# A change to a kernel

A Trainium2 kernel in Tile for eight cores. Each change is traced through the code before it is run; then its result is given, and at the end why.

## The inputs

From the reference program:

~~~python
kernel_name = 'mk_conv_attn_hybrid_d2_conv_nhwc512_r2_369eb1'
~~~

The reference program's inputs, by name, type and shape, before any split over the cores:

~~~text
x: bfloat16 [8, 32, 32, 256]
L0_conv_w_qkv: bfloat16 [256, 768]
L0_conv_q_gamma: bfloat16 [32]
L0_conv_q_beta: bfloat16 [32]
L0_conv_k_gamma: bfloat16 [32]
L0_conv_k_beta: bfloat16 [32]
L1_attn_w_qkv: bfloat16 [768, 256]
L1_attn_w_agg: bfloat16 [256, 256]
L1_attn_b_agg: bfloat16 [256]
L1_ffn_gate_weight: bfloat16 [1, 256, 8]
L1_ffn_experts: bfloat16 [8, 256, 256]
~~~

## The kernel

This version passes the check below. Parts that the changes do not touch are left out, as marked.

~~~python
import contextlib
import ml_dtypes
import numpy as np
import concourse.bass as bass
from concourse import mybir
from concourse.libnrt import get_dma_mask_from_physical, logical_to_physical_core_id
from concourse.libnrt import PhysicalAddress
F32 = mybir.dt.float32
BF = mybir.dt.bfloat16
I32 = mybir.dt.int32
ALU = mybir.AluOpType
ACT = mybir.ActivationFunctionType
AX = mybir.AxisListType
def input_shard_spec():
    return {"x": (("core_a", "core_b", "hbm"), None, None, None)}
def ub(ap, axis, n):
    a = ap.unsqueeze(axis)
    shape = list(a.shape)
    shape[axis] = n
    return a.broadcast_to(shape)
def flat(ap):
    return ap.rearrange("p a b -> p (a b)")
def kernel(tc, ins, outs):
# ... lines 24 to 32 left out
    eidx_np = np.tile(np.arange(1, 9, dtype=np.float32)[None, None, :], (128, 8, 1)).reshape(128, 64)
    pm = np.stack([(np.arange(128) // 32) % 2 == 0, (np.arange(128) // 32) % 2 == 1], axis=1)
# ... lines 35 to 42 left out
    NR, RC = 5, 15
# ... lines 44 to 58 left out
    cand_np = np.tile(cand_np.reshape(1, -1), (128, 1))
    edge_np = np.tile(edge_np.reshape(1, -1), (128, 1)).astype(np.float32)
# ... lines 61 to 65 left out
    with contextlib.ExitStack() as st:
        cp = st.enter_context(tc.tile_pool(name="cp", bufs=1))
        wk = st.enter_context(tc.tile_pool(name="wk", bufs=2))
        ep = st.enter_context(tc.tile_pool(name="ep", bufs=3))
        sgp = st.enter_context(tc.tile_pool(name="sgp", bufs=3))
        V, S, P, T = nc.vector, nc.scalar, nc.gpsimd, nc.tensor
        pid = nc.sync.partition_id()
        x_sb = cp.tile([128, 8, 256], BF, name="x_sb")
        xv = x_in.rearrange("b h w c -> (b h w c)").rearrange("(p t c) -> p t c", p=128, t=8)
        cb = cp.tile([128, 398], BF, name="cb")
# ... lines 76 to 79 left out
        w0 = cp.tile([128, 2, 768], BF, name="w0")
        nc.sync.dma_start(out=w0[:], in_=ins["L0_conv_w_qkv"].rearrange("(k p) e -> p k e", p=128))
        cf = cp.tile([128, 450], F32, name="cf")
        nc.sync.dma_start(out=cf[:], in_=cf_d[:, :])
        ident = cb[:, 0:128]
# ... lines 85 to 90 left out
        ident_f = cf[:, 320:448]
# ... lines 92 to 94 left out
        gb4 = cp.tile([4, 4, 32], BF, name="gb4")
        for i, k in enumerate(["L0_conv_q_gamma", "L0_conv_q_beta", "L0_conv_k_gamma", "L0_conv_k_beta"]):
            nc.sync.dma_start(out=gb4[i : i + 1, 0, :], in_=ins[k].rearrange("(o p) -> o p", o=1))
        w1n = cp.tile([128, 6, 256], BF, name="w1n")
        wan = cp.tile([128, 2, 256], BF, name="wan")
# ... lines 100 to 103 left out
        bagg = cp.tile([128, 256], BF, name="bagg")
        nc.sync.dma_start(out=bagg[:], in_=ins["L1_attn_b_agg"][:].partition_broadcast(128))
        gw = cp.tile([128, 2, 8], BF, name="gw")
        nc.sync.dma_start(out=gw[:], in_=ins["L1_ffn_gate_weight"].rearrange("o (k p) e -> p (o k) e", p=128))
        wx = cp.tile([128, 2, 8, 256], BF, name="wx")
# ... lines 109 to 111 left out
        cg = cp.tile([128, NR * RC * 8 + 1024], BF, name="cg")
        nc.sync.dma_start(out=cg[:], in_=cg_d[:, :])
        edge = cp.tile([128, NR * RC * 8], F32, name="edge")
        nc.sync.dma_start(out=edge[:], in_=ed_d[:, :])
        warm = cp.tile([128, 512], BF, name="warm")
        V.memset(warm[:], 0.0)
        e5 = cp.tile([128, 1], F32, name="e5")
        V.memset(e5[:], 1e-5)
        ones_bf = cp.tile([128, 128], BF, name="ones_bf")
        V.memset(ones_bf[:], 1.0)
        vaug = cp.tile([128, 8, 8, 64], BF, name="vaug")
        P.memset(vaug[:, :, :, 32:64], 1.0)
        x1b = cp.tile([128, 8, 256], F32, name="x1b")
        zt = [cp.tile([128, 2, 512], BF, name=f"zt{h}") for h in range(2)]
        w1t = cp.tile([128, 2, 768], BF, name="w1t")
        wat = cp.tile([128, 2, 256], BF, name="wat")
        qt = [[cp.tile([128, 512], BF, name=f"qt{g}{h}") for h in range(2)] for g in range(2)]
        kz = [[[cp.tile([128, 512], BF, name=f"kz{g}{par}{h}") for h in range(2)] for par in range(2)] for g in range(2)]
        def rstd(dst, var, scale=1.0):
            S.activation(out=dst, in_=var, func=ACT.Ln, bias=e5[:], scale=scale)
            S.activation(out=dst, in_=dst, func=ACT.Exp, scale=-0.5)
        lt = st.enter_context(tc.tile_pool(name="lt", bufs=1))
        ps = st.enter_context(tc.tile_pool(name="ps", bufs=2, space=bass.MemoryType.PSUM))
        po = st.enter_context(tc.tile_pool(name="po", bufs=2, space=bass.MemoryType.PSUM))
        pm = st.enter_context(tc.tile_pool(name="pm", bufs=2, space=bass.MemoryType.PSUM))
        def misc(shape, dt, name):
            return pm.tile(shape, dt, name=name, tag="m")
        if True:
            pre = lt
            turn = [0]
            def b1(shape, dt, name):
                turn[0] ^= 1
                if turn[0]:
                    return po.tile(shape, dt, name=name, tag="o")
                return misc(shape, dt, name)
            def b2(shape, dt, name):
                return ps.tile(shape, dt, name=name, tag="s")
            def gp_pad(alloc):
                pad = alloc([128, 512], F32, "pad")
                return pad[:]
            wps = b2([128, 2, 512], F32, "wps")
            def warmup(n, rhs=None, into=None):
                rhs = warm[:] if rhs is None else rhs
                into = wps[:, 0, :] if into is None else into
                for i in range(n):
                    T.matmul(into[:, 0 : rhs.shape[1]], lhsT=warm[:, 0:128], rhs=rhs, start=True, stop=True)
# ... lines 158 to 161 left out
            bst = cp.tile([128, 2, 6], F32, name="bst")
            gm0 = cp.tile([128, 2], F32, name="gm0")
            gm1 = cp.tile([128, 2, 2], F32, name="gm1")
            for h in range(2):
# ... lines 166 to 169 left out
                junk = wk.tile([128, 512], BF, name="junk")
                S.activation(out=junk[:], in_=xp[1][h][:], func=ACT.Square, scale=1.0 / 32, accum_out=gm1[:, h, 1:2])
                junk2 = wk.tile([128, 512], BF, name="junk")
# ... lines 173 to 175 left out
            w0t = pre.tile([128, 4, 256], BF, name="w0t", tag="w0t")
            w0c = pre.tile([128, 2, 512], BF, name="w0c", tag="w0c")
# ... lines 178 to 200 left out
            gs = cp.tile([128, 2, 2], F32, name="gs")
            V.tensor_copy(out=gs[:], in_=gp)
            gvar = cp.tile([128, 2], F32, name="gvar")
# ... lines 204 to 206 left out
            grs = cp.tile([128, 2], F32, name="grs")
            rstd(grs[:], gvar[:])
            gnb = cp.tile([128, 2], F32, name="gnb")
# ... lines 210 to 212 left out
            xn = [[pre.tile([128, 512], BF, name=f"xn{k}{h}") for h in range(2)] for k in range(2)]
# ... lines 214 to 224 left out
            gbf = cp.tile([128, 4], F32, name="gbf")
            V.tensor_copy(out=gbf[:], in_=gbp[:])
            mgk = cp.tile([128, 128], F32, name="mgk")
            P.tensor_scalar(out=mgk[:], in0=blkm, scalar1=gbf[:, 2:3], scalar2=None, op0=ALU.mult)
            mbk = cp.tile([128, 128], F32, name="mbk")
            P.tensor_scalar(out=mbk[:], in0=blkm, scalar1=gbf[:, 3:4], scalar2=None, op0=ALU.mult)
            bqb = cp.tile([128, 128], BF, name="bqb")
            P.tensor_scalar(out=bqb[:], in0=ones_bf[:], scalar1=gbf[:, 1:2], scalar2=None, op0=ALU.mult)
            vv = pre.tile([128, 8, 256], BF, name="vv", tag="E1")
            kr = pre.tile([128, 8, 256], BF, name="kr", tag="E0")
            qc = pre.tile([128, 2, 1024], BF, name="qc", tag="E2")
            ks = pre.tile([128, 2, 1024], BF, name="ks", tag="K")
            def by_channel(c0, h):
                pp = b1([128, 512], F32, "qp")
                for k in range(2):
                    T.matmul(pp[:], lhsT=w0c[:, k, c0 : c0 + 128], rhs=xn[k][h][:], start=k == 0, stop=k == 1)
                return pp
            for h in range(2):
                for g in range(2):
                    pp = by_channel(256 + 128 * g, h)
                    S.activation(out=ks[:, g, 512 * h : 512 * h + 512], in_=pp[:], func=ACT.Square)
            def variances(dst, sq):
                vp_ = b1([128, 8, 8], F32, "vp_")
                for t in range(8):
                    for g in range(2):
                        T.matmul(vp_[:, t, 4 * g : 4 * g + 4], lhsT=sq[:, g, 128 * t : 128 * t + 128], rhs=hmask, start=True, stop=True)
                rstd(dst[:], vp_[:])
            def kv_half(h, c0, w):
                pp = b2([128, 4, 256], F32, "kvp")
                for j in range(4):
                    for k in range(2):
                        T.matmul(pp[:, j, :], lhsT=xn[k][h][:, 128 * j : 128 * j + 128], rhs=w[:, k, c0 : c0 + 256], start=k == 0, stop=k == 1)
                return pp
            def v_half(h):
                pp = kv_half(h, 512, w0)
                if h == 0:
                    V.tensor_copy(out=vv[:, 0:4, :], in_=pp[:])
                else:
                    S.activation(out=vv[:, 4:8, :], in_=pp[:], func=ACT.Copy)
            def k_half(h):
                pp = kv_half(h, 256, w0c)
                for tp in range(2):
                    sl = slice(4 * h + 2 * tp, 4 * h + 2 * tp + 2)
                    V.tensor_tensor(
                        out=kr[:, sl, :].rearrange("p t (h d) -> p t h d", d=32),
                        in0=pp[:, 2 * tp : 2 * tp + 2, :].rearrange("p t (h d) -> p t h d", d=32),
                        in1=ub(krs[:, sl, :], 3, 32),
                        op=ALU.mult,
                    )
            qpp = {}
            def q_a(g, h):
                pp = by_channel(128 * g, h)
                sq = wk.tile([128, 512], BF, name="sq")
                S.activation(out=sq[:], in_=pp[:], func=ACT.Square)
                qpp[g, h] = (pp, sq)
            def q_b(g, h):
                pp, sq = qpp[g, h]
                vb = b1([128, 512], F32, "vb")
                T.matmul(vb[:], lhsT=hblk, rhs=sq[:], start=True, stop=True)
                rq = wk.tile([128, 512], F32, name="rq")
                rstd(rq[:], vb[:])
                V.tensor_tensor(out=qc[:, g, 512 * h : 512 * h + 512], in0=pp[:], in1=rq[:], op=ALU.mult)
            krs = cp.tile([128, 8, 8], F32, name="krs")
            v_half(0)
            variances(krs, ks)
            q_a(0, 0)
            k_half(0)
            k_half(1)
            q_a(1, 0)
            v_half(1)
            q_b(0, 0)
            dp = b2([128, 2, 128], F32, "dp")
            for g in range(2):
                for t in range(8):
                    T.matmul(dp[:, g, :], lhsT=kr[:, t, 128 * g : 128 * g + 128], rhs=vv[:, t, 128 * g : 128 * g + 128], start=t == 0, stop=t == 7)
            sv = b2([128, 256], F32, "sv")
            for t in range(8):
                T.matmul(sv[:], lhsT=ones_bf[:], rhs=vv[:, t, :], start=t == 0, stop=t == 7)
            q_b(1, 0)
            q_a(0, 1)
            bd = cp.tile([128, 2, 128], BF, name="bd")
            bdf = cp.tile([128, 2, 128], F32, name="bdf")
            V.tensor_tensor(out=bdf[:], in0=dp[:], in1=ub(mgk[:], 1, 2), op=ALU.mult)
            svm = cp.tile([128, 2, 128], F32, name="svm")
            V.tensor_tensor(out=svm[:], in0=sv[:].rearrange("p (g e) -> p g e", g=2), in1=ub(mbk[:], 1, 2), op=ALU.mult)
            V.tensor_tensor(out=bd[:], in0=bdf[:], in1=svm[:], op=ALU.add)
            bdq = cp.tile([128, 2, 128], BF, name="bdq")
            V.tensor_scalar(out=bdq[:], in0=bd[:], scalar1=gbf[:, 0:1], scalar2=None, op0=ALU.mult)
            q_a(1, 1)
            x1 = pre.tile([128, 8, 256], F32, name="x1", tag="X")
            z1 = pre.tile([128, 8, 256], BF, name="z1")
            st1 = cp.tile([128, 8, 6], F32, name="st1")
            mv1 = cp.tile([128, 8, 2], F32, name="mv1")
            rs1 = cp.tile([128, 8], F32, name="rs1")
            nm1 = cp.tile([128, 8], F32, name="nm1")
            oxs = {}
            def out_mm(t):
                if t % 2 == 0:
                    oxs[t // 2] = b2([128, 2, 256], F32, "ox") if t < 4 else po.tile([128, 2, 256], F32, name="ox", tag="o")
                ox = oxs[t // 2][:, t % 2, :]
                for g in range(2):
                    gsl = slice(128 * g, 128 * g + 128)
                    T.matmul(ox[:, gsl], lhsT=ident, rhs=x_sb[:, t, gsl], start=True, stop=False)
                    T.matmul(ox[:, gsl], lhsT=bqb[:], rhs=bd[:, g, :], start=False, stop=False)
                    T.matmul(ox[:, gsl], lhsT=qc[:, g, 128 * t : 128 * t + 128], rhs=bdq[:, g, :], start=False, stop=True)
            def norm1(h, src):
                sl = slice(4 * h, 4 * h + 4)
                for t in range(4 * h, 4 * h + 4):
                    V.bn_stats(out=st1[:, t, :], in_=src(t))
                for t in range(4 * h, 4 * h + 4):
                    V.bn_aggr(out=mv1[:, t, :], in_=st1[:, t, :])
                rstd(rs1[:, sl], mv1[:, sl, 1])
                by_act = (4, 5) if h else (2, 3)
                lo = by_act[0]
                V.scalar_tensor_tensor(out=nm1[:, lo : lo + 2], in0=mv1[:, lo : lo + 2, 0], scalar=-1.0, in1=rs1[:, lo : lo + 2], op0=ALU.mult, op1=ALU.mult)
                for t in range(4 * h, 4 * h + 4):
                    if t in by_act and h == 0:
                        S.activation(out=z1[:, t, :], in_=src(t), func=ACT.Identity, scale=rs1[:, t : t + 1], bias=nm1[:, t : t + 1])
                    else:
                        V.tensor_scalar(out=z1[:, t, :], in0=src(t), scalar1=mv1[:, t, 0:1], scalar2=rs1[:, t : t + 1], op0=ALU.subtract, op1=ALU.mult)
            def keep(tp):
                sl = slice(2 * tp, 2 * tp + 2)
                S.activation(out=x1[:, sl, :], in_=oxs[tp][:], func=ACT.Copy)
                P.tensor_tensor(out=x1b[:, sl, :], in0=x1[:, sl, :], in1=ub(bagg[:], 1, 2), op=ALU.add)
            def proj(b, h, pp=None, ks=(0, 1)):
                pp = misc([128, 512], F32, "pp") if pp is None else pp
                for k in ks:
                    T.matmul(pp[:], lhsT=w1t[:, k, 128 * b : 128 * b + 128], rhs=zt[h][:, k, :], start=k == 0, stop=k == 1)
                return pp
            def in_two(i, out_fn, g, h, eng):
                held = []
                hooks[i].append(lambda: held.append(proj((2 if out_fn is k_out else 0) + g, h, ks=(0,))))
                hooks[i + 1].append(lambda: out_fn(g, h, eng, held[0]))
            def q_out(g, h, eng, pp=None):
                pp = proj(g, h, pp, (0, 1) if pp is None else (1,))
                if eng is S:
                    S.activation(out=qt[g][h][:], in_=pp[:], func=ACT.Copy)
                else:
                    V.tensor_copy(out=qt[g][h][:], in_=pp[:])
            def k_out(g, h, engs, pp=None):
                pp = proj(2 + g, h, pp, (0, 1) if pp is None else (1,))
                for par in range(2):
                    if engs[par] is S:
                        S.activation(out=kz[g][par][h][:], in_=pp[:], func=ACT.Copy, scale=pmask[:, par : par + 1])
                    else:
                        V.tensor_scalar(out=kz[g][par][h][:], in0=pp[:], scalar1=pmask[:, par : par + 1], scalar2=None, op0=ALU.mult)
            def v_step(tp, js=(0, 1), held=[None]):
                if 0 in js:
                    held[0] = misc([128, 2, 256], F32, "vp")
                vp = held[0]
                for j in js:
                    t = 2 * tp + j
                    for k in range(2):
                        T.matmul(vp[:, j, :], lhsT=zt[t // 4][:, k, 128 * (t % 4) : 128 * (t % 4) + 128], rhs=w1t[:, k, 512:768], start=k == 0, stop=k == 1)
                if 1 not in js:
                    return
                V.tensor_copy(out=vaug[:, 2 * tp : 2 * tp + 2, :, 0:32], in_=vp[:].rearrange("p t (h d) -> p t h d", d=32))
            def turn1(h, eng):
                zp = misc([128, 2, 512], BF, "zp")
                for j in range(4):
                    for k in range(2):
                        T.transpose(out=zp[:, k, 128 * j : 128 * j + 128], in_=z1[:, 4 * h + j, 128 * k : 128 * k + 128], identity=ident)
                if eng is S:
                    S.activation(out=zt[h][:], in_=zp[:], func=ACT.Copy)
                else:
                    V.tensor_copy(out=zt[h][:], in_=zp[:])
            q_b(0, 1)
            for t in range(4):
                out_mm(t)
            norm1(0, lambda t: oxs[t // 2][:, t % 2, :])
            q_b(1, 1)
            for t in range(4, 8):
                out_mm(t)
            wq = misc([128, 512], F32, "pad")
            warmup(3, into=wq[:])
            turn1(0, V)
            keep(2)
            keep(3)
            warmup(2, into=wq[:])
            q_out(0, 0, S)
            k_out(0, 0, (S, V))
            keep(0)
            keep(1)
            v_step(0)
            v_step(1)
            norm1(1, lambda t: x1[:, t, :])
            man.__exit__(None, None, None)
        sat = [cp.tile([128, 2, 512], BF, name=f"sat{h}") for h in range(2)]
        x2 = lt.tile([128, 8, 256], F32, name="x2", tag="X")
        z2 = lt.tile([128, 8, 256], BF, name="z2", tag="K")
        st2 = cp.tile([128, 8, 6], F32, name="st2")
        mv2 = cp.tile([128, 8, 2], F32, name="mv2")
        rs2 = cp.tile([128, 8], F32, name="rs2")
        nm2 = cp.tile([128, 8], F32, name="nm2")
        z2t = [cp.tile([128, 2, 512], BF, name=f"z2t{h}") for h in range(2)]
        yy = lt.tile([128, 8, 8, 256], BF, name="yy")
        kk = cp.tile([128, 8, 8], F32, name="kk")
        kx = cp.tile([128, 8, 8, 8], BF, name="kx")
        xh = lt.tile([128, 4, 256], BF, name="xh", tag="w0t")
        xl = lt.tile([128, 4, 256], BF, name="xl", tag="w0c")
# ... lines 425 to 427 left out
        def scores(qh, g, pr, kt):
            sp = ps.tile([128, 2, 512], F32, name="sp", tag="s")
            for j in range(2):
                r = 64 * j
                T.matmul(
                    sp[:, j, :],
                    lhsT=kz[g][pr][kt // 4][r : r + 64, 128 * (kt % 4) : 128 * (kt % 4) + 128],
                    rhs=qt[g][qh][r : r + 64, :],
                    start=True,
                    stop=True,
                    tile_position=(r, 0),
                )
            return sp
        steps = [(0, 0, pr, kt) for kh in range(2) for pr in range(2) for kt in range(4 * kh, 4 * kh + 4)]
        steps += [(qh, g, pr, kt) for qh in range(2) for g in range(2) for pr in range(2) for kt in range(8) if (qh, g) != (0, 0)]
        hooks = [[] for _ in range(80)]
        def normalise(qh, g, pr, ov, later=lambda n, f: f()):
            sf = sgp.tile([128, 512], F32, name="sf")
            V.tensor_copy(out=sf[:], in_=ov[:])
            sg = wk.tile([128, 512], BF, name="sg")
            V.tensor_copy(out=sg[:], in_=sf[:])
            def sums():
# ... lines 450 to 452 left out
                rc = wk.tile([128, 4, 2], F32, name="rc")
                V.reciprocal(out=rc[:], in_=dn[:])
                rx = wk.tile([128, 8, 64], BF, name="rx")
                V.tensor_copy(out=rx[:], in_=ub(flat(rc[:]), 2, 64))
                def spread():
                    rb = misc([128, 512], F32, "rb")
                    for o in range(4):
                        T.matmul(rb[:, 128 * o : 128 * o + 128], lhsT=flat(rx[:, 2 * o : 2 * o + 2, :]), rhs=ident, start=True, stop=True)
                    for j in range(2):
                        r = 32 * (pr + 2 * j)
                        V.tensor_tensor(out=sat[qh][r : r + 32, g, :], in0=rb[64 * j : 64 * j + 32, :], in1=sf[64 * j : 64 * j + 32, :], op=ALU.mult)
# ... lines 464 to 466 left out
        def attention():
            sps = [scores(*steps[0]), scores(*steps[1])]
            for i in range(64):
                if i < 64:
                    qh, g, pr, kt = steps[i]
                    if kt == 0:
                        ov = po.tile([128, 512], F32, name="ov", tag="o")
                        ovs[qh, g, pr] = ov
                    ov = ovs[qh, g, pr]
                    e = ep.tile([128, 2, 512], BF, name="e")
                    S.activation(out=e[:], in_=sps.pop(0)[:], func=ACT.Exp, scale=inv_s)
                    if i + 2 < 64:
                        sps.append(scores(*steps[i + 2]))
                    for j in range(2):
                        h = 4 * g + pr + 2 * j
                        T.matmul(ov[64 * j : 64 * j + 64, :], lhsT=vaug[:, kt, h, :], rhs=e[:, j, :], start=kt == 0, stop=kt == 7, tile_position=(0, 64 * j))
                    if kt == 7 and i < 63:
                        normalise(qh, g, pr, ov, lambda n, f, i=i: hooks[i + n].append(f))
                for f in hooks[i]:
                    f()
        def agg(tp, js=(0, 1), held=[None]):
            if 0 in js:
                held[0] = misc([128, 2, 256], F32, "ap_")
            ap_ = held[0]
            t0 = 2 * tp
            for j in js:
                o = 128 * (2 * tp + j)
                for g in range(2):
                    T.matmul(ap_[:, j, :], lhsT=sat[0][:, g, o : o + 128], rhs=wat[:, g, :], start=g == 0, stop=g == 1)
            if 1 not in js:
                return
            sl = slice(t0, t0 + 2)
            V.tensor_tensor(out=x2[:, sl, :], in0=ap_[:], in1=x1b[:, sl, :], op=ALU.add)
            for t in (t0, t0 + 1):
                V.bn_stats(out=st2[:, t, :], in_=x2[:, t, :])
            for t in (t0, t0 + 1):
                V.bn_aggr(out=mv2[:, t, :], in_=st2[:, t, :])
        def norm2():
            rstd(rs2[:, 0:4], mv2[:, 0:4, 1])
            for t in range(4):
                V.tensor_scalar(out=z2[:, t, :], in0=x2[:, t, :], scalar1=mv2[:, t, 0:1], scalar2=rs2[:, t : t + 1], op0=ALU.subtract, op1=ALU.mult)
        aps = []
        def residual(tp):
            ap_ = misc([128, 2, 256], F32, "ap_")
            aps.append(ap_)
            for i, part in enumerate((xh, xl)):
                T.matmul(flat(ap_[:]), lhsT=ident, rhs=flat(part[:, 2 * tp : 2 * tp + 2, :]), start=i == 0, stop=False)
        def tail():
            ov = ovs[1, 1, 1]
            sf = sgp.tile([128, 512], F32, name="sf")
            sg = wk.tile([128, 512], BF, name="sg")
            rx = wk.tile([128, 8, 64], BF, name="rx")
            half = [slice(256 * tp, 256 * tp + 256) for tp in range(2)]
            for tp in range(2):
                residual(tp)
            for q in half:
                V.tensor_copy(out=sf[:, q], in_=ov[:, q])
                V.tensor_copy(out=sg[:, q], in_=sf[:, q])
            busy(1)
            for tp in range(2):
                dn = small([128, 2, 2], F32, "dn")
                for o in range(2):
                    T.matmul(dn[:, o, :], lhsT=sg[:, 256 * tp + 128 * o : 256 * tp + 128 * o + 128], rhs=sel2, start=True, stop=True)
                rc = wk.tile([128, 2, 2], F32, name="rc")
                V.reciprocal(out=rc[:], in_=dn[:])
                V.tensor_copy(out=rx[:, 4 * tp : 4 * tp + 4, :], in_=ub(flat(rc[:]), 2, 64))
            busy(1)
            for tp in range(2):
                rb = small([128, 256], F32, "rb")
                for o in range(2):
                    i = 2 * (2 * tp + o)
                    T.matmul(rb[:, 128 * o : 128 * o + 128], lhsT=flat(rx[:, i : i + 2, :]), rhs=ident, start=True, stop=True)
                for j in range(2):
                    r = 32 * (1 + 2 * j)
                    V.tensor_tensor(out=sat[1][r : r + 32, 1, half[tp]], in0=rb[64 * j : 64 * j + 32, :], in1=sf[64 * j : 64 * j + 32, half[tp]], op=ALU.mult)
            for tp in range(2):
                for j in range(2):
                    o = 128 * (2 * tp + j)
                    T.matmul(aps[tp][:, j, :], lhsT=sat[1][:, 0, o : o + 128], rhs=wat[:, 0, :], start=False, stop=False)
            busy(1)
            for tp in range(2):
                for j in range(2):
                    o = 128 * (2 * tp + j)
                    T.matmul(aps[tp][:, j, :], lhsT=sat[1][:, 1, o : o + 128], rhs=wat[:, 1, :], start=False, stop=j == 1)
                busy(1 + 3 * tp)
                t0 = 4 + 2 * tp
                sl = slice(t0, t0 + 2)
# ... lines 554 to 560 left out
            fill(4)
            busy(4)
            for tp in range(2):
                t0 = 4 + 2 * tp
                for j in range(2):
                    t = t0 + j
                    if tp == 0:
                        S.activation(out=z2[:, t, :], in_=aps[tp][:, j, :], func=ACT.Identity, scale=rs2[:, t : t + 1], bias=nm2[:, t : t + 1])
                    else:
                        V.tensor_scalar(out=z2[:, t, :], in0=aps[tp][:, j, :], scalar1=mv2[:, t, 0:1], scalar2=rs2[:, t : t + 1], op0=ALU.subtract, op1=ALU.mult)
            for tp in range(2):
                zp = small([128, 2, 256], BF, "zp2")
                for j in range(2):
                    for k in range(2):
                        T.transpose(out=zp[:, k, 128 * j : 128 * j + 128], in_=z2[:, 4 + 2 * tp + j, 128 * k : 128 * k + 128], identity=ident)
                zq = z2t[1][:, :, 256 * tp : 256 * tp + 256]
                if tp == 0:
                    S.activation(out=zq, in_=zp[:], func=ACT.Copy)
                else:
                    V.tensor_copy(out=zq, in_=zp[:])
            for tp in range(2):
                S.activation(out=x2[:, 4 + 2 * tp : 6 + 2 * tp, :], in_=aps[tp][:], func=ACT.Copy)
            fill(2)
            logits(1, small)
            busy(3)
        def turn2(js=(0, 1, 2, 3), held=[None]):
            if 0 in js:
                held[0] = misc([128, 2, 512], BF, "zp2")
            zp2 = held[0]
            for j in js:
                for k in range(2):
                    T.transpose(out=zp2[:, k, 128 * j : 128 * j + 128], in_=z2[:, j, 128 * k : 128 * k + 128], identity=ident)
            if 3 in js:
                V.tensor_copy(out=z2t[0][:], in_=zp2[:])
        def logits(qh, alloc=misc):
            lp = alloc([128, 4, 8], F32, "lp")
            for j in range(4):
                for k in range(2):
                    T.matmul(lp[:, j, :], lhsT=z2t[qh][:, k, 128 * j : 128 * j + 128], rhs=gw[:, k, :], start=k == 0, stop=k == 1)
            sl = slice(4 * qh, 4 * qh + 4)
            V.tensor_scalar(out=kx[:, sl, :, :], in0=ub(lp[:], 2, 8), scalar1=1e-6, scalar2=None, op0=ALU.max)
            V.tensor_scalar(out=kk[:, sl, :], in0=lp[:], scalar1=1e-6, scalar2=None, op0=ALU.max)
        def expert(t, ee, eng, alloc):
            qh, j = t // 4, t % 4
            yp = alloc([128, 2, 512], F32, "yp") if alloc is wide else alloc([128, 1, 512], F32, "yp")
            if alloc is wide:
                last[0] = yp
            yp = yp[:, 0, :]
            def half(k):
                T.matmul(yp, lhsT=z2t[qh][:, k, 128 * j : 128 * j + 128], rhs=wx[:, k, 2 * ee : 2 * ee + 2, :].rearrange("p e o -> p (e o)"), start=k == 0, stop=k == 1)
                if k == 1:
                    ye = yy[:, t, 2 * ee : 2 * ee + 2, :].rearrange("p e o -> p (e o)")
                    if eng is V:
                        V.tensor_copy(out=ye, in_=yp)
                    else:
                        S.activation(out=ye, in_=yp, func=ACT.Copy)
            return half
        def small(shape, dt, name):
            return po.tile(shape, dt, name=name, tag="o")
        def wide(shape, dt, name):
            return ps.tile(shape, dt, name=name, tag="s")
        pend = []
        last = [None]
        def busy(n):
            if last[0] is None:
                last[0] = wide([128, 2, 512], F32, "yp")
            warmup(n, into=last[0][:, 1, :])
        def fill(n):
            for _ in range(n):
                if not pend and todo:
                    half = expert(*todo.pop(0), S, wide)
                    pend.extend([lambda: half(0), lambda: half(1)])
                if pend:
                    pend.pop(0)()
                else:
                    busy(1)
        hooks[0].append(lambda: turn1(1, V))
        in_two(2, k_out, 0, 1, (V, V))
        hooks[4].append(lambda: v_step(2, (0,)))
        hooks[5].append(lambda: v_step(2, (1,)))
        hooks[6].append(lambda: v_step(3, (0,)))
        hooks[7].append(lambda: v_step(3, (1,)))
        in_two(8, q_out, 1, 0, V)
        in_two(10, k_out, 1, 0, (V, V))
        in_two(16, k_out, 1, 1, (V, V))
        in_two(20, q_out, 0, 1, V)
        in_two(22, q_out, 1, 1, V)
        for tp in range(2):
            for j in range(2):
                hooks[37 + 2 * tp + j].append(lambda tp=tp, j=j: agg(tp, (j,)))
        hooks[44].append(norm2)
        for j in range(4):
            hooks[46 + j].append(lambda j=j: turn2((j,)))
        hooks[52].append(lambda: logits(0))
        early = []
        todo = [(t, ee) for t in range(8) for ee in range(4)]
        for i in (53, 55, 60):
            te = todo.pop(0)
            early.append(te)
            held = []
            def first(te=te, held=held):
                held.append(expert(*te, V, misc))
                held[0](0)
            hooks[i].append(first)
            hooks[i + 1].append(lambda held=held: held[0](1))
        LIMIT = 74.0
        flag_v = {}
        peak = cp.tile([128, 2], F32, name="peak")
        head_rows = hblk.rearrange("p (m s) -> p m s", s=4)[:, :, 0]
        def channel_tiles(which):
            return [[kz[g][par][h] for par in range(2)] for g in range(2) for h in range(2)] if which else [[qt[g][h]] for g in range(2) for h in range(2)]
        def square_of(which, i, n):
            at = 8 * which + 2 * i + n
            return yy[:, 4 + at // 4, 2 * (at % 4) : 2 * (at % 4) + 2, :].rearrange("p e o -> p (e o)")
        def squares(which):
            for i, group in enumerate(channel_tiles(which)):
                for n, t_ in enumerate(group):
                    P.tensor_tensor(out=square_of(which, i, n), in0=t_[:], in1=t_[:], op=ALU.mult)
        def peaks(which, ns, held=[None]):
            if 0 in ns:
                held[0] = misc([128, 512], F32, "nn")
            nn = held[0]
            groups = channel_tiles(which)
            for n in ns:
                for i in range(4):
                    T.matmul(nn[32 * i : 32 * i + 32, :], lhsT=head_rows, rhs=square_of(which, i, n), start=n == 0, stop=n == len(groups[0]) - 1, tile_position=(0, 32 * i))
            if len(groups[0]) - 1 in ns:
                V.tensor_reduce(out=peak[:, which : which + 1], in_=nn[:], axis=AX.X, op=ALU.max)
        def flag(i, held=[None]):
            if i == 0:
                held[0] = misc([1, 2, 128], F32, "pt")
            pt = held[0]
            T.matmul(pt[:, i, :], lhsT=peak[:, i : i + 1], rhs=ident_f, start=True, stop=True)
            if i == 0:
                return
            pk = cp.tile([1, 2], F32, name="pk")
            V.tensor_reduce(out=pk[:], in_=pt[:], axis=AX.X, op=ALU.max)
            fl = cp.tile([1, 1], I32, name="fl")
            V.tensor_scalar(out=fl[:], in0=pk[:, 0:1], scalar1=pk[:, 1:2], scalar2=LIMIT * LIMIT / 32.0, op0=ALU.mult, op1=ALU.is_gt)
            flag_v["t"] = fl
        def load_flag():
            flag_v["v"] = nc.values_load(flag_v["t"][0:1, 0:1], min_val=0, max_val=1)
        def guarded():
            for qh in range(2):
                for g in range(2):
                    for pr in range(2):
                        ended = (qh, g, pr) == (1, 1, 1)
                        ov = ovs[1, 1, 1] if ended else po.tile([128, 512], F32, name="ov", tag="o")
                        rows = []
                        for j in range(2):
                            r = 64 * j
                            top = wk.tile([128, 4], F32, name="top")
                            for o in range(4):
                                sp = ps.tile([128, 2, 512], F32, name="sp", tag="s")
                                for kh in range(2):
                                    T.matmul(sp[:, kh, :], lhsT=qt[g][qh][r : r + 64, 128 * o : 128 * o + 128], rhs=kz[g][pr][kh][r : r + 64, :], start=True, stop=True, tile_position=(r, 0))
                                V.tensor_reduce(out=top[:, o : o + 1], in_=flat(sp[:]), axis=AX.X, op=ALU.max)
                            mt = misc([1, 512], F32, "mt")
                            for o in range(4):
                                T.matmul(mt[:, 128 * o : 128 * o + 128], lhsT=top[:, o : o + 1], rhs=ident_f, start=True, stop=True)
                            row = wk.tile([1, 512], BF, name="junk")
                            V.tensor_scalar(out=row[:], in0=mt[:], scalar1=-1.0, scalar2=None, op0=ALU.mult)
                            rows.append(row)
                        for kt in range(8):
                            sp = ps.tile([128, 2, 512], F32, name="sp", tag="s")
                            for j in range(2):
                                r = 64 * j
                                T.matmul(
                                    sp[:, j, :],
                                    lhsT=kz[g][pr][kt // 4][r : r + 64, 128 * (kt % 4) : 128 * (kt % 4) + 128],
                                    rhs=qt[g][qh][r : r + 64, :],
                                    start=True,
                                    stop=False,
                                    tile_position=(r, 0),
                                )
                            for j in range(2):
                                T.matmul(sp[:, j, :], lhsT=ones_bf[0:1, :], rhs=rows[j][:], start=False, stop=True)
                            e = ep.tile([128, 2, 512], BF, name="e")
                            S.activation(out=e[:], in_=sp[:], func=ACT.Exp, scale=inv_s)
                            for j in range(2):
                                T.matmul(ov[64 * j : 64 * j + 64, :], lhsT=vaug[:, kt, 4 * g + pr + 2 * j, :], rhs=e[:, j, :], start=kt == 0, stop=kt == 7, tile_position=(0, 64 * j))
                        if not ended:
                            normalise(qh, g, pr, ov)
            for tp in range(2):
                agg(tp)
            norm2()
            turn2()
            logits(0)
            for te in early:
                half = expert(*te, V, misc)
                half(0)
                half(1)
        hooks[17].append(lambda: squares(1))
        hooks[24].append(lambda: squares(0))
        hooks[29].append(lambda: peaks(1, (0,)))
        hooks[30].append(lambda: peaks(1, (1,)))
        hooks[32].append(lambda: peaks(0, (0,)))
        hooks[34].append(lambda: flag(0))
        hooks[36].append(lambda: flag(1))
        hooks[50].append(load_flag)
        hooks[54].append(lambda: tc.mark_branch_hint_location("guard", flag_v["v"], engines=[mybir.EngineType.PE]))
        with tc.manual_schedule(engines={mybir.EngineType.PE, mybir.EngineType.Activation}):
            attention()
        with tc.If(flag_v["v"] == 0, preferred_fallthrough_block=False, label="guard") as safe:
            pass
        with safe.Else():
# ... lines 767 to 769 left out
        with nc.allow_low_precision(reason="column and row factors meet bf16 gates in the sums"), tc.high_priority(offset=20000), tc.manual_schedule(engines={mybir.EngineType.PE, mybir.EngineType.Activation}):
            kb = cp.tile([128, 8, 8], BF, name="kb")
            V.tensor_copy(out=kb[:], in_=kk[:])
            kt_ps = small([64, 128], BF, "kt_ps")
            T.transpose(out=kt_ps[:], in_=kb[:].rearrange("p t e -> p (t e)"), identity=ident)
            ktt = cp.tile([64, 128], BF, name="ktt")
            V.tensor_copy(out=ktt[:], in_=kt_ps[:])
            r = None
            for it in range(8):
                cs = small([64, 8], F32, "cs")
                T.matmul(cs[:], lhsT=ident[0:64, 0:64], rhs=offb, start=True, stop=False)
                for t in range(8):
                    rhs = ones_bf[:, 0:8] if r is None else r[:, t : t + 1].broadcast_to([128, 8])
                    T.matmul(cs[:], lhsT=kx[:, t, :, :].rearrange("p a e -> p (a e)"), rhs=rhs, start=False, stop=t == 7)
                if it == 7:
                    cb_ps = small([128, 8], F32, "cb_ps")
                    for t in range(8):
                        T.matmul(cb_ps[:], lhsT=r[:, t : t + 1].broadcast_to([128, 128]), rhs=kb[:, t, :], start=t == 0, stop=t == 7)
                    cbr = cp.tile([128, 8], F32, name="cbr")
                    V.reciprocal(out=cbr[:], in_=cb_ps[:])
                    break
                cw = wk.tile([64, 8], BF, name="cw")
# ... lines 792 to 796 left out
                r = wk.tile([128, 8], BF, name="r")
                V.reciprocal(out=r[:], in_=rs_ps[:])
            V.tensor_tensor(out=kk[:], in0=kk[:], in1=ub(cbr[:], 1, 8), op=ALU.mult)
            rf = cp.tile([128, 8], F32, name="rf")
# ... lines 801 to 803 left out
            d = cp.tile([128, 8, 8], F32, name="d")
            dh = wk.tile([128, 8, 8], BF, name="dh")
            V.tensor_copy(out=dh[:], in_=kk[:])
            for i in range(NR):
                fill(6)
                cmp = wk.tile([128, 8, RC, 8], BF, name="cmp")
# ... lines 810 to 818 left out
                ge = wk.tile([128, 8 * RC], F32, name="ge")
                V.scalar_tensor_tensor(out=ge[:], in0=cn[:], scalar=127.5, in1=edge[:, 8 * RC * i : 8 * RC * (i + 1)], op0=ALU.is_ge, op1=ALU.mult)
                m = wk.tile([128, 8], F32, name="m")
                V.tensor_reduce(out=m[:], in_=ge[:].rearrange("p (r e) -> p e r", e=8), axis=AX.X, op=ALU.max)
                src = kk if i == 0 else d
                if i < NR - 1:
                    dh = wk.tile([128, 8, 8], BF, name="dh")
# ... lines 826 to 828 left out
            val = cp.tile([128, 8, 8], F32, name="val")
            V.scalar_tensor_tensor(out=val[:], in0=d[:], scalar=0.0, in1=eidx.rearrange("p (t e) -> p t e", e=8), op0=ALU.is_gt, op1=ALU.mult)
            sel = cp.tile([128, 8, 8], F32, name="sel")
            V.scalar_tensor_tensor(out=sel[:], in0=d[:], scalar=0.0, in1=kk[:], op0=ALU.is_gt, op1=ALU.mult)
            mx = cp.tile([128, 8], F32, name="mx")
            V.tensor_reduce(out=mx[:], in_=val[:], axis=AX.X, op=ALU.max)
            V.tensor_tensor(out=val[:], in0=val[:], in1=ub(mx[:], 2, 8), op=ALU.is_equal)
            gg = cp.tile([128, 8, 8], BF, name="gg")
            V.tensor_tensor(out=gg[:], in0=sel[:], in1=val[:], op=ALU.mult)
        NP = 8
        TP = 8 // NP
        fin = [cp.tile([128, TP * 256], BF, name=f"fin{i}") for i in range(NP)]
        every = [lt.tile([128, 8, TP * 256], BF, name=f"every{i}", tag=f"E{i % 8}") for i in range(NP)]
# ... lines 842 to 845 left out
        for t in range(8):
            dg = wk.tile([128, 128, 8], BF, name="dg")
            V.tensor_tensor(out=dg[:], in0=ident8, in1=ub(gg[:, t, :], 1, 128), op=ALU.mult)
            fp = po.tile([128, 256], F32, name="fp", tag="o")
# ... lines 850 to 879 left out
~~~

## The check

Each version is built for the chip and then run in the instruction-level simulator with its race detector on. The run must end, and the outputs must be finite and agree with the reference within bounds. A version can fail by a data race, a semaphore race, a deadlock, NaN or inf, wrong values, a read of memory that it has not written, or a refusal by the build. The simulator fills memory that was never written with NaN and refuses most reads of bytes that still belong to an earlier tile. Tile gives a tile its slot at its first write; tiles of one tag take their slots in the order in which the code first writes them, while other ready work may be reordered; a deadlock over slots is found when the kernel is built.

## Change 1, to the kernel above

~~~diff
--- before.py
+++ after.py
@@ -256,11 +256,7 @@
                         T.matmul(pp[:, j, :], lhsT=xn[k][h][:, 128 * j : 128 * j + 128], rhs=w[:, k, c0 : c0 + 256], start=k == 0, stop=k == 1)
                 return pp
             def v_half(h):
-                pp = kv_half(h, 512, w0)
-                if h == 0:
-                    V.tensor_copy(out=vv[:, 0:4, :], in_=pp[:])
-                else:
-                    S.activation(out=vv[:, 4:8, :], in_=pp[:], func=ACT.Copy)
+                V.tensor_copy(out=vv[:, 4 * h : 4 * h + 4, :], in_=kv_half(h, 512, w0)[:])
             def k_half(h):
                 pp = kv_half(h, 256, w0c)
                 for tp in range(2):
@@ -287,12 +283,13 @@
             krs = cp.tile([128, 8, 8], F32, name="krs")
             v_half(0)
             variances(krs, ks)
+            k_half(0)
             q_a(0, 0)
-            k_half(0)
             k_half(1)
+            v_half(1)
             q_a(1, 0)
-            v_half(1)
             q_b(0, 0)
+            q_b(1, 0)
             dp = b2([128, 2, 128], F32, "dp")
             for g in range(2):
                 for t in range(8):
@@ -300,7 +297,6 @@
             sv = b2([128, 256], F32, "sv")
             for t in range(8):
                 T.matmul(sv[:], lhsT=ones_bf[:], rhs=vv[:, t, :], start=t == 0, stop=t == 7)
-            q_b(1, 0)
             q_a(0, 1)
             bd = cp.tile([128, 2, 128], BF, name="bd")
             bdf = cp.tile([128, 2, 128], F32, name="bdf")
@@ -354,7 +350,7 @@
             def in_two(i, out_fn, g, h, eng):
                 held = []
                 hooks[i].append(lambda: held.append(proj((2 if out_fn is k_out else 0) + g, h, ks=(0,))))
-                hooks[i + 1].append(lambda: out_fn(g, h, eng, held[0]))
+                hooks[i + 2].append(lambda: out_fn(g, h, eng, held[0]))
             def q_out(g, h, eng, pp=None):
                 pp = proj(g, h, pp, (0, 1) if pp is None else (1,))
                 if eng is S:
@@ -388,21 +384,22 @@
                     S.activation(out=zt[h][:], in_=zp[:], func=ACT.Copy)
                 else:
                     V.tensor_copy(out=zt[h][:], in_=zp[:])
-            q_b(0, 1)
             for t in range(4):
                 out_mm(t)
+            q_b(0, 1)
             norm1(0, lambda t: oxs[t // 2][:, t % 2, :])
             q_b(1, 1)
-            for t in range(4, 8):
-                out_mm(t)
             wq = misc([128, 512], F32, "pad")
-            warmup(3, into=wq[:])
+            warmup(5, into=wq[:])
             turn1(0, V)
+            out_mm(4)
+            out_mm(5)
             keep(2)
-            keep(3)
-            warmup(2, into=wq[:])
             q_out(0, 0, S)
             k_out(0, 0, (S, V))
+            out_mm(6)
+            out_mm(7)
+            keep(3)
             keep(0)
             keep(1)
             v_step(0)
@@ -522,7 +519,7 @@
             for q in half:
                 V.tensor_copy(out=sf[:, q], in_=ov[:, q])
                 V.tensor_copy(out=sg[:, q], in_=sf[:, q])
-            busy(1)
+            turn2()
             for tp in range(2):
                 dn = small([128, 2, 2], F32, "dn")
                 for o in range(2):
@@ -581,17 +578,18 @@
             for tp in range(2):
                 S.activation(out=x2[:, 4 + 2 * tp : 6 + 2 * tp, :], in_=aps[tp][:], func=ACT.Copy)
             fill(2)
+            logits(0, small)
             logits(1, small)
             busy(3)
         def turn2(js=(0, 1, 2, 3), held=[None]):
             if 0 in js:
-                held[0] = misc([128, 2, 512], BF, "zp2")
+                held[0] = wide([128, 2, 512], BF, "zp2")
             zp2 = held[0]
             for j in js:
                 for k in range(2):
                     T.transpose(out=zp2[:, k, 128 * j : 128 * j + 128], in_=z2[:, j, 128 * k : 128 * k + 128], identity=ident)
             if 3 in js:
-                V.tensor_copy(out=z2t[0][:], in_=zp2[:])
+                S.activation(out=z2t[0][:], in_=zp2[:], func=ACT.Copy)
         def logits(qh, alloc=misc):
             lp = alloc([128, 4, 8], F32, "lp")
             for j in range(4):
@@ -634,38 +632,23 @@
                     pend.pop(0)()
                 else:
                     busy(1)
-        hooks[0].append(lambda: turn1(1, V))
-        in_two(2, k_out, 0, 1, (V, V))
-        hooks[4].append(lambda: v_step(2, (0,)))
-        hooks[5].append(lambda: v_step(2, (1,)))
-        hooks[6].append(lambda: v_step(3, (0,)))
-        hooks[7].append(lambda: v_step(3, (1,)))
-        in_two(8, q_out, 1, 0, V)
-        in_two(10, k_out, 1, 0, (V, V))
-        in_two(16, k_out, 1, 1, (V, V))
+        hooks[2].append(lambda: turn1(1, V))
+        hooks[4].append(lambda: k_out(0, 1, (V, V)))
+        hooks[6].append(lambda: v_step(2))
+        hooks[8].append(lambda: v_step(3))
+        hooks[10].append(lambda: q_out(1, 0, V))
+        hooks[12].append(lambda: k_out(1, 0, (V, V)))
+        hooks[14].append(lambda: k_out(1, 1, (V, V)))
         in_two(20, q_out, 0, 1, V)
-        in_two(22, q_out, 1, 1, V)
+        in_two(28, q_out, 1, 1, V)
         for tp in range(2):
             for j in range(2):
-                hooks[37 + 2 * tp + j].append(lambda tp=tp, j=j: agg(tp, (j,)))
-        hooks[44].append(norm2)
-        for j in range(4):
-            hooks[46 + j].append(lambda j=j: turn2((j,)))
-        hooks[52].append(lambda: logits(0))
-        early = []
+                hooks[38 + 4 * tp + 2 * j].append(lambda tp=tp, j=j: agg(tp, (j,)))
+        hooks[47].append(norm2)
         todo = [(t, ee) for t in range(8) for ee in range(4)]
-        for i in (53, 55, 60):
-            te = todo.pop(0)
-            early.append(te)
-            held = []
-            def first(te=te, held=held):
-                held.append(expert(*te, V, misc))
-                held[0](0)
-            hooks[i].append(first)
-            hooks[i + 1].append(lambda held=held: held[0](1))
         LIMIT = 74.0
         flag_v = {}
-        peak = cp.tile([128, 2], F32, name="peak")
+        peak = cp.tile([128, 2], BF, name="peak")
         head_rows = hblk.rearrange("p (m s) -> p m s", s=4)[:, :, 0]
         def channel_tiles(which):
             return [[kz[g][par][h] for par in range(2)] for g in range(2) for h in range(2)] if which else [[qt[g][h]] for g in range(2) for h in range(2)]
@@ -686,13 +669,10 @@
                     T.matmul(nn[32 * i : 32 * i + 32, :], lhsT=head_rows, rhs=square_of(which, i, n), start=n == 0, stop=n == len(groups[0]) - 1, tile_position=(0, 32 * i))
             if len(groups[0]) - 1 in ns:
                 V.tensor_reduce(out=peak[:, which : which + 1], in_=nn[:], axis=AX.X, op=ALU.max)
-        def flag(i, held=[None]):
-            if i == 0:
-                held[0] = misc([1, 2, 128], F32, "pt")
-            pt = held[0]
-            T.matmul(pt[:, i, :], lhsT=peak[:, i : i + 1], rhs=ident_f, start=True, stop=True)
-            if i == 0:
-                return
+        def flag():
+            pt = misc([1, 2, 128], F32, "pt")
+            for i in range(2):
+                T.matmul(pt[:, i, :], lhsT=peak[:, i : i + 1], rhs=ident, start=True, stop=True)
             pk = cp.tile([1, 2], F32, name="pk")
             V.tensor_reduce(out=pk[:], in_=pt[:], axis=AX.X, op=ALU.max)
             fl = cp.tile([1, 1], I32, name="fl")
@@ -744,20 +724,13 @@
             for tp in range(2):
                 agg(tp)
             norm2()
-            turn2()
-            logits(0)
-            for te in early:
-                half = expert(*te, V, misc)
-                half(0)
-                half(1)
-        hooks[17].append(lambda: squares(1))
-        hooks[24].append(lambda: squares(0))
-        hooks[29].append(lambda: peaks(1, (0,)))
-        hooks[30].append(lambda: peaks(1, (1,)))
-        hooks[32].append(lambda: peaks(0, (0,)))
-        hooks[34].append(lambda: flag(0))
-        hooks[36].append(lambda: flag(1))
-        hooks[50].append(load_flag)
+        hooks[15].append(lambda: squares(1))
+        hooks[31].append(lambda: squares(0))
+        hooks[24].append(lambda: peaks(1, (0,)))
+        hooks[26].append(lambda: peaks(1, (1,)))
+        hooks[37].append(lambda: peaks(0, (0,)))
+        hooks[46].append(flag)
+        hooks[52].append(load_flag)
         hooks[54].append(lambda: tc.mark_branch_hint_location("guard", flag_v["v"], engines=[mybir.EngineType.PE]))
         with tc.manual_schedule(engines={mybir.EngineType.PE, mybir.EngineType.Activation}):
             attention()
~~~

### Trace

1. The hunks, in order.
 - `v_half`: both halves are evacuated by VectorE; touches `kvp` (tag "s") and `vv`.
 - Prologue order: `k_half(0)` moves before `q_a(0, 0)`, `v_half(1)` before `q_a(1, 0)`, and `q_b(1, 0)` before `dp`/`sv`; tags "s", "o", "m", `sq`, `rq`.
 - `in_two`: the second half runs at `i + 2`; tag "m" is held longer.
 - Prologue end: `q_b(0, 1)` follows `out_mm(0..3)`; `out_mm(4..7)` moves behind `turn1(0, V)` in two pairs; `wq` warms up 5 times at once.
 - `tail`: `turn2()` replaces one `busy(1)`; `logits(0, small)` is added.
 - `turn2`: `wide` (tag "s") instead of `misc`; ScalarE evacuates into `z2t[0]`.
 - Hooks: projections, `v_step`, `agg` and `norm2` get new numbers; the early experts go; `todo` starts with 32 entries.
 - `peak` becomes BF; `flag` becomes one call using `ident`.
 - `guarded` loses `turn2`, `logits(0)` and the early experts; `squares`, `peaks`, `flag` and `load_flag` get new numbers.

2. `v_half`. `kv_half(h, 512, w0)[:]` is [128, 4, 256] F32 in PSUM, and the output is `vv[:, 4 * h : 4 * h + 4, :]`. For h = 0 that is rows 0..3, for h = 1 rows 4..7. One PSUM input on VectorE into SBUF is legal, and all eight rows that `dp` and `sv` read are covered.

3. Do the two slots of "s" stall in the new prologue? The writes come as v0, k0, k1, v1, `dp`, `sv`, ox0, ox1. k1 needs an earlier evacuation such as v0's copy. v1 needs k0's `tensor_tensor`, which needs `krs`. `variances(krs, ks)` stands before `k_half(0)` and its `rstd` is issued before any `sq` of `q_a`. `dp` and `sv` wait only for VectorE evacuations of k1 and v1. ox0 and ox1 wait for `bdf` and `svm`, which read finished matmuls and the masks. No wait points forward on TensorE.

4. Do `b1` slots jam? `turn[0] ^= 1` alternates pools. The calls are vp_ (X), pp00 (Y), pp10 (X), vb00 (Y), vb10 (X), pp01 (Y), pp11 (X), vb01 (Y), vb11 (X), the same sequence as before. At `q_b(0, 0)` pool Y holds pp00 and takes vb00. At `q_b(1, 0)` pool X holds pp10 and takes the slot of vp_, freed by `rstd(dst[:], vp_[:])`. At `q_b(0, 1)` Y holds pp01 and takes one freed by `q_b(0, 0)`. The `sq` tag with two buffers holds at most two pending: (0,0) and (1,0), then (0,1) and (1,1), whose predecessors were read by the earlier `vb` matmuls. Two slots suffice at every point.

5. Moved `out_mm`. For t = 0..3 the operand `qc[:, g, 128 * t : ...]` covers columns 0..511, written by `q_b(0, 0)` and `q_b(1, 0)`, both earlier. For t = 4..7, columns 512..1023 come from `q_b(0, 1)` and `q_b(1, 1)`, also earlier. ox0 and ox1 occupy both "s" slots until `keep(0)` and `keep(1)`, and no "s" tile is first written between; the next is `scores`. ox2 and ox3 take "o" slots, free once the `q_b` products are done. `keep(2)` follows `out_mm(5)` and `keep(3)` follows `out_mm(7)`, and `norm1(1, ...)` reads `x1` rows 4..7 after both.

6. On ScalarE, `q_b(0, 1)`'s `rstd` now precedes `norm1(0)`'s. It waits for `vb`, issued on TensorE after `out_mm(3)`, which waits on `bd` and `bdq` from VectorE. TensorE then meets `vb11`, `wq`, and the transposes, which need `z1` rows 0..3. None of those needs a later ScalarE instruction in a circle. `wq` has no reader; its slot is needed by a later "m" tile and frees after the fifth warmup.

7. Are the attention producers still ahead of their readers? `scores(*steps[i + 2])` is issued before the hooks of step i.
 - zt[1]: hook 2; its reader `k_out(0, 1)` is hook 4.
 - kz[0][*][1]: hook 4; step 8 is issued at i = 6.
 - vaug rows 4, 5: hook 6, used at step 8; rows 6, 7: hook 8, used at step 10.
 - qt[1][0] and kz[1][*][0]: hooks 10 and 12; step 16 is issued at i = 14.
 - kz[1][*][1]: hook 14; step 20 is issued at i = 18.
 - qt[0][1]: hook 22; step 32 is issued at i = 30.
 - qt[1][1]: hook 30; step 48 is issued at i = 46.
 Each write is earlier in program order.

8. Does the longer hold on "m" lock up? Held spans are 20→22, 28→30, 24→26, 38→40 and 42→44. None overlap. `normalise` fires at i = 11, 15, 23, 31, 39, 47, 55, and its `dn` and `rb` come at offsets partly left out. The printed `rb` is finished and read inside one callback, so one held tile leaves the other slot circulating. Slots come from a free pool, so a held tile does not block the other slot's reuse. The offsets are unseen, yet no printed line holds two across a step.

9. Guard chain. `squares(1)` at 15 follows hook 14, the last `kz` write. `squares(0)` at 31 follows hook 30, the last `qt` write. The scratch is `at = 8 * which + 2 * i + n`: which = 1 gives 8..15 (yy row 5), which = 0 gives 0, 2, 4, 6 (row 4), disjoint. `peaks(1)` runs at 24 and 26, `peaks(0)` at 37, `flag` at 46, the load at 52, the hint at 54. `hooks[46].append(flag)` matches the no-argument definition.

10. `peak` in BF: VectorE writes a max of PSUM fp32 to SBUF bf16, a legal output. The matmul takes bf16 `peak[:, i : i + 1]` [128, 1] with bf16 `ident` into fp32 `pt[:, i, :]`, legal. Would a low-precision check object? The operation is a maximum, which accumulates nothing; the Trainium skill does not say what the builder tests. Rounding changes the product by under one percent, and the other branch computes the same attention. Some risk of a refusal remains.

11. `agg` at 38, 40, 42, 44 reads `sat[0]`, last filled from the normalise of step 31; moving later from 37 only adds slack. `norm2` at 47 follows the last `bn_aggr` of hook 44. `x2` takes the slot of `x1` by tag "X", whose last readers are in the prologue.

12. `turn2` in `tail`. The two `residual` tiles hold both "m" slots, so a `misc` tile there would stall; `wide` avoids that. `zp2` is 2 × 512 × 2 = 2048 bytes, inside a 4096-byte slot, and each transpose stays in one bank with even, unit-step runs. ScalarE frees it. `busy` then makes its own `yp` since `last[0]` is still None. Where `tail` is called lies in left-out lines; its use of `ovs[1, 1, 1]` and `z2` fits a call after the branch, where the Else path has redone `agg` and `norm2`.

13. Readers of what moved. `fill(4)` pops (0, 0) first, reading `z2t[0]`, written by `turn2` earlier in `tail`. `logits(0, small)` writes `kx` and `kk` rows 0..3 before `kb` copies `kk`. Both `lp` tiles use "o", whose `ov` has already been read. The 32 experts now leave 64 halves; `fill` visibly consumes 4 + 2 + 30 = 36. Before, 29 experts left 58 against the same 36, so the remainder is drained in left-out code in either case, from the same `todo` list.

14. Weighing: no printed line gives a stall, a stale read or a lost write. The riskiest new access is the `peak` reduction in BF, closed as far as possible by `op=ALU.max` and the bf16 `ident`. Next are the longer "m" holds, closed by non-overlapping spans. The forecast is a pass, with a build refusal or a slot deadlock as the residual risks.

Verdict before the run: it passes the check (chance of passing: 77 in 100).

### Result

The version passed the check.

## Why change 1 passed

A near version deadlocked:

~~~text
concourse.bass_interp.DeadlockException: Deadlock detected!
Tile zp2_2489 (needed by I-2490, InstMatmult from kernel.py::590) is waiting for a slot of tag 'm' of pool 'pm' (bufs=2); all of that tag's slots are held by ap__2479, ap__2482.
If the tiles on a line above must be live at the same time, raise bufs= for their tag or give some of them another tag.
Core 0, ins I-2491, InstMatmult from kernel.py::590 deadlocked waiting for instruction I-2490, InstMatmult from kernel.py::590 to start in instruction I-2491
Core 0, ins I-2492, InstMatmult from kernel.py::590 deadlocked waiting for instruction I-2491, InstMatmult from kernel.py::590 to start in instruction I-2492
[cut]
~~~

From that version to this one:

~~~diff
--- before.py
+++ after.py
@@ -584,5 +584,5 @@
         def turn2(js=(0, 1, 2, 3), held=[None]):
             if 0 in js:
-                held[0] = misc([128, 2, 512], BF, "zp2")
+                held[0] = wide([128, 2, 512], BF, "zp2")
             zp2 = held[0]
             for j in js:
~~~

The place where the change could most easily have broken is `turn2()` inside `tail`. Just before it, `residual(tp)` runs for both values of `tp`; each call takes `misc([128, 2, 256], F32, "ap_")`, tag "m" of a pool built with `bufs=2`. Both tiles stay live far beyond `turn2()`: later matmuls accumulate into `aps[tp]`, and the copies into `x2` read them near the end of `tail`.

A third "m" tile first written in between can get no slot, and on TensorE the matmuls that would finish the two `ap_` tiles stand behind its transposes. `held[0] = wide([128, 2, 512], BF, "zp2")` takes tag "s" of pool `ps` instead. The 64 score tiles have been read by then, and `S.activation(out=z2t[0][:], in_=zp2[:], func=ACT.Copy)` frees the slot.

The near version differs only in that line, with `misc`. Its message names the wait and the holders: `zp2_2489` waits for tag 'm' of pool 'pm', "all of that tag's slots are held by ap__2479, ap__2482". In the earlier kernel `turn2` used `misc` safely because its hooks ran during attention, before `residual`.

The rule, that a tag with two slots cannot give a third tile while both holders need later work, comes from the code and the message.

On a chip. No chip run of this version is shown, and a pass in the simulator leaves that open.

The trace in hindsight. Step 12 decided it: both `residual` tiles hold "m", and `wide` avoids the stall.

Step 4's list is incomplete. It says the `b1` calls are "vp_ (X), pp00 (Y), pp10 (X)" and "the same sequence as before". The four `by_channel` calls for `ks` also go through `b1`, and in the earlier kernel `q_a(0, 1)` also followed `q_b(1, 0)`, so the order of these calls is indeed unchanged; but the list leaves out those four. They leave the alternation as listed.

Step 6 is wrong to say that the `rstd` of `q_b(0, 1)` "now precedes norm1(0)'s": it preceded it in the earlier kernel too, and what moved is that `q_b(0, 1)` now follows `out_mm(0..3)`.

Step 9 names the wrong rows of `yy`. With `yy[:, 4 + at // 4, ...]`, the values 8..15 fall in rows 6 and 7, and 0, 2, 4, 6 fall in rows 4 and 5. The two sets are still disjoint, so its conclusion stands.

Step 10's doubt about the build and step 8's about "m" are settled for this simulator run. Step 8 rested on left-out offsets in `normalise`; steps 12 and 13 on the left-out call of `tail` and the left-out drain of experts.

To carry over. When a helper that allocates a PSUM tile is moved to a new call site, list the tiles of its tag already live there and whether their release waits on work queued behind the new tile.
